# A change to a kernel

A Trainium2 kernel in raw Bass. Each change is traced through the code before it is run; then its result is given, and at the end why.

## The inputs

From the reference program:

~~~python
kernel_name = 'mk_prb_d2_jaxref_r8_3b51f5'
~~~

The reference program's inputs, by name, type and shape:

~~~text
L0_attn_x: float32 [1, 2048, 128]
L0_attn_gamma: float32 [128]
L0_attn_w_q: float32 [128, 1024]
L0_attn_w_kv: float32 [128, 2048]
L0_attn_null_kv: float32 [16, 4, 64]
L0_attn_q_scale: float32 [64]
L0_attn_k_scale: float32 [64]
L0_attn_w_out: float32 [1024, 128]
L0_ffn_ln_g: float32 [128]
L0_ffn_ln_b: float32 [128]
L0_ffn_Wr: float32 [128, 7]
L0_ffn_W1: float32 [7, 128, 512]
L0_ffn_W3: float32 [7, 128, 512]
L0_ffn_W2: float32 [7, 512, 128]
L0_ffn_W1s: float32 [128, 512]
L0_ffn_W3s: float32 [128, 512]
L0_ffn_W2s: float32 [512, 128]
L1_attn_W_q: float32 [128, 128]
L1_attn_b_q: float32 [128]
L1_attn_W_k: float32 [128, 128]
L1_attn_b_k: float32 [128]
L1_attn_W_v: float32 [128, 128]
L1_attn_b_v: float32 [128]
L1_attn_W_o: float32 [128, 128]
L1_attn_b_o: float32 [128]
L1_ffn_Wg: float32 [128, 8]
L1_ffn_W1: float32 [8, 128, 512]
L1_ffn_b1: float32 [8, 512]
L1_ffn_W2: float32 [8, 512, 128]
L1_ffn_b2: float32 [8, 128]
~~~

## The kernel

This version passes the check below. Parts that the changes do not touch are left out, as marked.

~~~python
from contextlib import ExitStack
from dataclasses import dataclass
import numpy as np
import concourse.bass as bass
from concourse import mybir
ALU = mybir.AluOpType
ACT = mybir.ActivationFunctionType
F32 = mybir.dt.float32
F16 = mybir.dt.float16
BF16 = mybir.dt.bfloat16
U32 = mybir.dt.uint32
I32 = mybir.dt.int32
AX_X = mybir.AxisListType.X
P = 128
# ... lines 15 to 17 left out
QW = 512
NQB = T // QW
TPQ = QW // P
# ... lines 21 to 43 left out
HPG1 = 4
GROUPS = H1 // HPG1
# ... lines 46 to 95 left out
def prepare(nc, mem, layer, dram, parts=None):
    routed = E - 1 if layer == 0 else E
    capacity = CAP0 if layer == 0 else CAP1
    with ExitStack() as ctx:
        def sb(name, shape, dt=F32):
            return ctx.enter_context(nc.sbuf_tensor(f"{name}_{layer}", shape, dt))
        def sem(name):
            return ctx.enter_context(nc.semaphore(f"{name}_{layer}"))
# ... lines 104 to 120 left out
        before = sb("before", [P, 2 * NT, E])
# ... lines 122 to 379 left out
        def _(pool):
# ... lines 381 to 385 left out
            if layer == 1:
                pool.memset(mem.values_all[:, :, :, :, :], 1.0).then_inc(values_set, 1)
# ... lines 388 to 393 left out
        def _(act):
# ... lines 395 to 402 left out
            act.activation(small[:, 7, :], small[:, 6, :], ACT.Exp).then_inc(exp_ready, 1)
            if layer == 1:
                act.activation(soft[:, :, :], soft[:, :, :], ACT.Exp).then_inc(exp_ready, 1)
                act.wait_ge(raw_ready, NT)
                act.wait_ge(values_set, 1)
                for a in range(HPG1):
                    v = raw[:, :, 2 * P:3 * P].rearrange("p t (g a d) -> p g t a d", a=HPG1, d=DH1)
                    act.copy(mem.values_all[:, :, :, a, 0:DH1], v[:, :, :, a, :])
                for n in range(2 * PARTS):
                    for half in range(2):
                        u = 2 * n + half
                        act.wait_ge(parts_turned, u + 1)
                        act.copy(part_t[:, n, 2 * QW * half:2 * QW * (half + 1)], ps_t[u % 3]).then_inc(parts_read, 1)
# ... lines 416 to 418 left out
        def _(pe):
# ... lines 420 to 437 left out
            if layer == 1:
# ... lines 439 to 446 left out
                for n in range(2 * PARTS):
                    pe.wait_ge(parts_ready, n + 1)
                    for half in range(2):
                        u = 2 * n + half
                        if u >= 3:
                            pe.wait_ge(parts_read, u - 2)
                        for j in range(NT // 2):
                            mm = pe.transpose(ps_t[u % 3][:, P * j:P * j + P],
                                              part[:, n // PARTS, n % PARTS, NT // 2 * half + j, :], mem.ident_h[:, :])
# ... lines 456 to 481 left out
def experts(nc, mem, layer, dram, beside=None):
    with ExitStack() as ctx:
        def sb(name, shape, dt=F32):
            return ctx.enter_context(nc.sbuf_tensor(f"f_{name}_{layer}", shape, dt))
        def sem(name):
            return ctx.enter_context(nc.semaphore(f"f_{name}_{layer}"))
        def banks(name, n):
            return [ctx.enter_context(nc.psum_tensor(f"f_{name}{k}_{layer}", [P, QW], F32)) for k in range(n)]
# ... lines 490 to 708 left out
                                    ([(result[b][0:odd, whole:whole + 1, :], ps_y[b][0:odd, P * whole:P * whole + D])] if odd else [])):
                    ins = dve.tensor_copy(here.rearrange("p c d -> p (c d)"), there)
                ins.then_inc(y_read, 1)
            def add_shared(q):
                dve.wait_ge(down_done, q + 1)
                acc = mem.acc[:, TPQ * q:TPQ * q + TPQ, :].rearrange("p t d -> p (t d)")
                dve.tensor_tensor(acc, ps_y[q % 2][:, :], acc, ALU.add).then_inc(y_read, 1)
            def step(i, blocks):
                places = places_of(i, blocks) if is_along(i) else None
                def along(count):
                    for _ in range(count if places else 0):
                        beside.vector(dve, next(places), units)
                for n in range(blocks):
                    g = i * step_blocks + n
                    for f in range(FC):
                        if f == 1 and is_block(g + 1):
                            turn_x(g + 1, (n + 1) % 2)
                        if gated:
                            gate_unit(n % 2, width, f, g * FC + (shared * FC + f + 1))
                        along(1 if f != 1 or n == 0 else 1 + TPQ)
                        if f == FC - 1 and n > 0:
                            take((n - 1) % 2, g + shared, i * (per * row_dmas) + ((n - 1) // 2 + 1) * row_dmas)
                along(TPQ)
                take((blocks - 1) % 2, g + (shared + 1), i * (per * row_dmas) + ((blocks - 1) // 2 + 1) * row_dmas)
            if beside:
                beside.clear(dve)
            dve.memset(result[0][:, 0, 0:1], 0.0).then_inc(y_read, 2)
            dve.memset(result[0][:, 0, 1:2], 0.0).then_inc(stored[0], row_dmas)
            dve.memset(result[1][:, 0, 0:1], 0.0).then_inc(stored[1], row_dmas)
            for q in range(shared):
                for f in range(FC):
                    gate_unit(q % 2, QW, f, FC * q + f + 1)
                    if f == FC - 1 and q > 0:
                        add_shared(q - 1)
            if gated:
                add_shared(NQB - 1)
            turn_x(0, 0)
            run(dve, step)
SLOTS0 = [(qb, kb) for qb in range(NQB) for kb in range(TPQ * qb + TPQ)]
NS0 = len(SLOTS0)
KT0 = NT + 1
ENDS0 = [SLOTS0.index((qb, TPQ * qb + TPQ - 1)) for qb in range(NQB)]
LATE0 = [c for c in range(NCH) if CHUNKS[c][0] >= NT - TPQ]
EARLY0 = [[c for c in range(NCH) if CHUNKS[c][0] // TPQ == qb] for qb in range(NQB - 1)]
QK_UNITS0 = NT // 2
V_UNITS0 = (KT0 + TPQ - 1) // TPQ
WINDOW = 32
WPC = QW // WINDOW
NW = NULLS + T // WINDOW
TAB_W = KT0 + NQB * NW
NPROB = 4
RING0 = 3
PAIR_LOADS0 = 4
ZEROED0 = 12
NEWTON = 3
NEWTON_STEPS = 3 + 3 * NEWTON
EARLY_AT0 = {0: (20, 23), 1: (24, 31), 2: (31, NS0 - 1)}
MAX_AT0 = [[("late", c) for c in part] for part in spread(LATE0, 0, len(LATE0) - 1, NS0)]
for qb0, (begin, end) in EARLY_AT0.items():
    for slot0, part0 in enumerate(spread(EARLY0[qb0], begin, end, NS0)):
        MAX_AT0[slot0] += [("early", c) for c in part0]
NULLS_AT0 = len(LATE0) + 4
class Ahead0:
    def __init__(self, qk):
        self.qk = {qk + u: u for u in range(QK_UNITS0)}
        self.square = {qk + 2 * g + 2: g for g in range(NQB)}
        self.sum = {qk + 2 * g + 3: g for g in range(NQB)}
        self.newton = {qk + 2 * NQB + 2 + k: (k,) for k in range(NEWTON + 1)}
        self.norm = {qk + 2 * NQB + NEWTON + 3 + g: g for g in range(NQB)}
# ... lines 778 to 784 stand in the diff
V_AT0 = {2 + u: u for u in range(V_UNITS0)}
TRANS_AT0 = {2 * g + 1: g for g in range(NQB)}
def raws0(first, last, x):
    if x >= 2 or last:
        return []
    if first and x == 0:
        return [(1, FIRST0), (2, AFTER_FIRST0)]
    return [(x + 2, NEXT0)]
NEG_AT0 = {len(LATE0) - 1: (0, NQB - 1)} | {end: (1, qb) for qb, (_, end) in EARLY_AT0.items()}
TURN_AT0 = {1: (0, 2), 17: (0, NQB - 1), 25: (1, 0), 33: (1, 1)}
DEN_AT0 = {(end + 2) % NS0: qb for qb, end in enumerate(ENDS0)}
TAKE_AT0 = {(end + 3) % NS0: qb for qb, end in enumerate(ENDS0)}
INVERT_AT0 = {(end + 4) % NS0: qb for qb, end in enumerate(ENDS0)}
SPREAD_AT0 = {(end + 5) % NS0: qb for qb, end in enumerate(ENDS0)}
SCALE_AT0 = {(end + 6) % NS0: qb for qb, end in enumerate(ENDS0)}
OUT_AT0 = {(end + 7) % NS0: qb for qb, end in enumerate(ENDS0)}
TAIL0 = 8
@dataclass
class Unit:
    kind: str
    what: tuple
    at: int
    num: int
    acts: bool
    nth: int
    free: tuple
class Ring0:
    def __init__(self, last=None):
        self.at, self.counts = 0, [0, 0]
        self.last = list(last or [None] * RING0)
    def put(self, kind, what, acts=False):
        bank = self.at % RING0
        unit = Unit(kind, what, self.at, sum(self.counts), acts, self.counts[acts], self.last[bank])
        self.last[bank] = (acts, unit.nth)
        self.at += 1
        self.counts[acts] += 1
        return unit
    def skip(self):
        self.at += 1
    def carried(self):
        assert self.at % RING0 == 0
        return [(acts, nth - self.counts[acts]) for acts, nth in self.last]
def mask_half(mem, a, h, start, stop):
    rows = slice(P // 2 * a, P // 2 * a + P // 2)
    if a != h:
        return mem.swapped[rows, 0:P], mem.swapped[rows, P + start:P + stop]
    if start < P:
        return mem.ident_b[rows, :], mem.mask_qb[rows, start:stop]
    return mem.ident_b[rows, :], mem.mask_kb[rows, start - P:stop - P]
def mask_queries(pe, mem, blocks):
    for h in range(2):
        lo, last = P // 2 * h, []
        for a in range(2):
            select, mask = mask_half(mem, a, h, lo, P)
            last.append(pe.matmul(blocks[a][:, lo:P], select, mask, start=False, stop=h == 1))
    return last
def mask_keys(pe, mem, blocks, lo, hi):
    for h in range(2):
        end = min(hi, P + P // 2) if h == 0 else hi
        for a in range(2):
            select, mask = mask_half(mem, a, h, P + lo, P + end)
            mm = pe.matmul(blocks[a][:, 0:end - lo], select, mask, start=False, stop=h == 1)
    return mm
HALF_LOADS0 = 6
def prologue0():
    ring = Ring0()
    out = [ring.put("qk", (0, u), True) for u in range(QK_UNITS0)]
    out += [ring.put("v", (0, u), True) for u in range(V_UNITS0)]
    out += [ring.put("trans", (0, k, g)) for g in range(NQB) for k in range(2)]
    out += [ring.put("nulls", (0, a)) for a in range(2)]
    for qb in range(NQB - 1):
# ... lines 856 to 932 left out
def attention0(nc, mem, dram):
    with ExitStack() as ctx:
        def sb(name, shape, dt=F32):
            return ctx.enter_context(nc.sbuf_tensor(f"a0_{name}", shape, dt))
        def sem(name):
            return ctx.enter_context(nc.semaphore(f"a0_{name}"))
# ... lines 939 to 944 left out
        newton = sb("newton", [P, 2, NT * 4])
# ... lines 946 to 953 left out
        prob = sb("prob", [P, NPROB, 2, QW])
# ... lines 955 to 968 left out
        ps_st = [ctx.enter_context(nc.psum_tensor(f"a0_st{k}", [P, 2, QW], F32)) for k in range(2)]
        ps_ot = ctx.enter_context(nc.psum_tensor("a0_ot", [P, QW], F32))
# ... lines 971 to 996 left out
        newton_step = sem("newton_step")
# ... lines 998 to 1087 left out
        def _(pe):
# ... lines 1089 to 1092 left out
            def put(unit, base, pair, i):
# ... lines 1094 to 1140 left out
                elif kind == "den":
                    x, qb = what
                    end = ENDS0[qb]
                    pe.wait_ge(added, i * (2 * NS0) + NS0 * x + end + 1 - (NS0 if qb == NQB - 1 else 0))
                    pe.wait_ge(exp_done, i * (2 * NS0) + NS0 * x + end + 1 - (NS0 if qb == NQB - 1 else 0))
                    buf, c0 = end % NPROB, first_col0(0, TPQ - 1)
                    for a in range(2):
                        pe.matmul(bank[64 * a:64 * a + 64, :], ones[:, :], prob_sum[:, qb % 2, a, :], start=True, stop=False)
                    for a in range(2):
                        pe.matmul(bank[64 * a:64 * a + 64, QW - NULLS:QW], ones[:, :], prob[:, buf, a, 0:NULLS],
                                  start=False, stop=False)
                    for a in range(2):
                        mm = pe.matmul(bank[64 * a:64 * a + 64, c0:QW], ones[:, :], prob[:, buf, a, c0:QW],
# ... lines 1154 to 1164 left out
            def scores(x, s):
                qb, kb = SLOTS0[s]
                st = ps_st[s % 2]
                r = kb - TPQ * qb
                c0 = first_col0(qb, kb)
# ... lines 1170 to 1182 left out
                mm = products(kb, c0, slice(QW * qb + c0, QW * qb + QW), r >= 0)
                if r >= 0:
                    skip = NULLS if r == 0 else 0
                    mm = masked(c0, skip, P - skip)
# ... lines 1187 to 1190 left out
            def weighted(x, s):
                qb, kb = SLOTS0[s]
                c0 = first_col0(qb, kb)
                end = kb == TPQ * qb + TPQ - 1
                if end:
                    for a in range(2):
                        pe.matmul(ps_ot[64 * a:64 * a + 64, QW - NULLS:QW], values[x][:, kb + 1, a, :],
                                  prob[:, s % NPROB, a, 0:NULLS], start=False, stop=False)
                for a in range(2):
                    mm = pe.matmul(ps_ot[64 * a:64 * a + 64, c0:QW], values[x][:, kb, a, :], prob[:, s % NPROB, a, c0:QW],
# ... lines 1201 to 1237 left out
        def _(act):
            def take_out(qb, slots, count):
# ... lines 1240 to 1242 left out
                act.activation(out_raw[qb % 2][:, :], ps_ot[:, :], ACT.Copy).then_inc(ot_read, 1)
# ... lines 1244 to 1270 left out
            def step(i, first=False, last=False):
                base = base0(i)
                for n, x, s, one, two in slots0(first, last)[0]:
# ... lines 1274 to 1277 left out
                    if x < 2:
                        qb, kb = SLOTS0[s]
                        c0, r = first_col0(qb, kb), kb - TPQ * qb
                        act.wait_ge(st_full, slots + 1)
                        if n >= NPROB or not first:
                            act.wait_ge(pv_done, slots - NPROB + 1)
                            act.wait_ge(added, slots - NPROB + 1)
                        for a in range(2):
                            at = r + TPQ * (NQB - 1)
                            e = act.activation(prob[:, s % NPROB, a, c0:QW], ps_st[s % 2][:, a, c0:QW], ACT.Exp,
                                               bias=table[x][:, a, at:at + 1])
                            if r == TPQ - 1:
                                e = act.activation(prob[:, s % NPROB, a, 0:NULLS], ps_st[s % 2][:, a, 0:NULLS], ACT.Exp,
                                                   bias=table[x][:, a, at + 1:at + 2])
                        e.then_inc(exp_done, 1)
                    for unit in one + two:
                        if unit.kind == "den":
                            take(unit, base, i * (2 * NQB) + outs_before(*unit.what))
                        elif unit.acts or unit.kind == "trans":
                            take(unit, base)
                    for pair, at in raws0(first, last, x):
                        if s in at.square:
                            g = at.square[s]
                            taken = place0("qk", (pair, 2 * g + 1), first, last).nth + 1
                            squares(2 * i + pair, g, base[2] + taken)
            act.wait_ge(zeroed, ZEROED0)
            for unit in prologue0()[0]:
                if unit.acts or unit.kind == "trans":
                    take(unit, (0, 0, 0))
                    if unit.kind == "qk" and unit.what[1] % 2 == 1:
                        squares(0, unit.what[1] // 2, unit.nth + 1)
            step(0, first=True)
            with act.Fori(1, PAIRS // 2 - 1) as i:
                step(i)
            step(PAIRS // 2 - 1, last=True)
        @block.gpsimd
        def _(pool):
            def add(i, n, x, s, first, last):
                qb, kb = SLOTS0[s]
                r, c0 = kb - TPQ * qb, first_col0(qb, kb)
                slots = i * (2 * NS0) + n
                into = prob_sum[:, qb % 2, :, :]
                here = prob[:, s % NPROB, :, :]
                if kb == 0 or r == TPQ - 1:
                    return
                pool.wait_ge(exp_done, slots + 1)
                if kb == 1:
                    if qb >= 2 or x == 1 or not first:
                        pool.wait_ge(pv_done, slots - s + ENDS0[(qb + 2) % NQB] + 1 - (NS0 if qb < 2 else 0))
                    before = prob[:, (s - 1) % NPROB, :, :]
                    if c0 > 0:
                        pool.tensor_tensor(into[:, :, 0:c0], before[:, :, 0:c0],
                                           ones[:, 0:1].unsqueeze(1).to_broadcast([P, 2, c0]), ALU.mult)
                    pool.tensor_tensor(into[:, :, c0:QW], before[:, :, c0:QW], here[:, :, c0:QW],
                                       ALU.add).then_inc(added, 2)
                else:
                    pool.wait_ge(added, slots)
                    pool.tensor_tensor(into[:, :, c0:QW], into[:, :, c0:QW], here[:, :, c0:QW],
                                       ALU.add).then_inc(added, 2 if r == TPQ - 2 else 1)
            def normalise(pair, g):
                rows = raw[:, TPQ * g:TPQ * g + TPQ, :].rearrange("p t (g d) -> p t g d", d=DH0)
                r = rnorm[:, 4 * TPQ * g:4 * TPQ * (g + 1)].rearrange("p (t g) -> p t g", g=4)
                pool.wait_ge(newton_step, pair * NEWTON_STEPS + NEWTON_STEPS)
                pool.tensor_tensor(rows, rows, r.unsqueeze(3).to_broadcast([P, TPQ, 4, DH0]), ALU.mult).then_inc(qn_done, 1)
            def scale_out(qb, count):
                pool.wait_ge(rden_loaded, 32 * count + 32)
                pool.wait_ge(ot_read, count + 1)
                pool.tensor_tensor(out_t[:, :], out_raw[qb % 2][:, :], rden[:, :], ALU.mult).then_inc(scaled, 1)
# ... lines 1346 to 1351 stand in the diff
                        scale_out(SCALE_AT0[s], i * (2 * NQB) + outs_before(x, SCALE_AT0[s]))
                    ahead = 2 if s == ENDS0[3] else 1
                    if x < 2 and x + ahead < (2 if last else 4) and not (first and x + ahead < 3):
                        for g in POOL_NORM0.get(s, ()):
                            normalise(2 * i + x + ahead, g)
            link = chain(pool, zeroed)
            link(pool.memset(ones[:, :], 1.0))
            link(pool.memset(k_shift[:, :], 0.0))
            for a in range(2):
                link(pool.memset(k_shift[64 * a:64 * a + 1, :], 1.0))
            for x in range(2):
                link(pool.memset(q_shift[x][:, :], 0.0))
                link(pool.memset(k_hi[x][:, KW:P * KT0], 0.0))
                link(pool.memset(k_lo[x][:, KW:P * KT0], 0.0))
                link(pool.memset(values[x][:, NT, :, :], 0.0))
            for c in range(CHOICES):
                pool.indirect_dma_start(back[c // NT][:, c % NT, :], None, mem.expert_out[0][:, :],
                                        bass.IndirectOffsetOnAxis(ap=mem.slot_from[0][:, c:c + 1], axis=0)).then_inc(gathered, 16)
            pool.wait_ge(gathered, 16 * CHOICES)
            for k in range(2):
                weights = mem.weights[0][:, NT * k:NT * k + NT].unsqueeze(2).to_broadcast([P, NT, D])
                pool.tensor_tensor(back[k][:, :, :], back[k][:, :, :], weights, ALU.mult).then_inc(combined, 1)
            for k in range(2):
                pool.wait_ge(combined, k + 2)
                pool.tensor_tensor(mem.acc[:, :, :], mem.acc[:, :, :], back[k][:, :, :], ALU.add).then_inc(combined, 1)
            step(0, first=True)
            with pool.Fori(1, PAIRS // 2 - 1) as i:
                step(i)
            step(PAIRS // 2 - 1, last=True)
        @block.vector
        def _(dve):
            def take(unit, base, pair, i):
                kind, what, bank = unit.kind, unit.what, bank_of(unit)
                dve.wait_ge(ring_full, base[0] + unit.num + 1)
                if kind == "nulls":
                    a = what[1]
                    dve.tensor_copy(maxima[:, :, a, :, 0:NULLS],
                                    bank[:, 0:NULLS * NT].rearrange("p (q j n) -> p q j n", q=NQB, j=TPQ)).then_inc(done_v, 1)
                elif kind == "max":
                    x, a, c = what
                    qt, n, lo, hi = CHUNKS[c]
                    at, count = NULLS + WPC * n, (hi - lo) // WINDOW
                    dve.reduce_max(maxima[:, qt // TPQ, a, qt % TPQ, at:at + count],
                                   bank[:, 0:hi - lo].rearrange("p (w k) -> p w k", k=WINDOW), AX_X).then_inc(done_v, 1)
                elif kind == "trans":
                    x, k, g = what
                    (hi, lo), at = (((q_hi, q_lo), 0), ((k_hi, k_lo), NULLS))[k]
                    cols = slice(at + QW * g, at + QW * g + QW)
                    dve.wait_ge(hi_done, pair * (2 * NQB) + 2 * g + k + 1)
                    dve.scalar_tensor_tensor(out=lo[x % 2][:, cols], in0=bank[:, :], scalar=mem.scales[:, k:k + 1],
                                             in1=hi[x % 2][:, cols], op0=ALU.mult, op1=ALU.subtract).then_inc(done_v, 1)
                elif kind == "turn":
                    qb = what[1]
                    if not (isinstance(pair, int) and pair == 0 and qb < 2):
                        dve.wait_ge(row_loaded[(qb + 2) % NQB], 32 * pair + (32 if qb >= 2 else 0))
                    dve.tensor_copy(max_row[qb % 2][:, :], bank[:, :].bitcast(F16)[0:2 * TPQ, 0:P]).then_inc(done_v, 1)
                elif kind == "out":
                    qb = what[1]
                    acc = mem.acc[:, TPQ * qb:TPQ * qb + TPQ, :].rearrange("p t d -> p (t d)")
                    dve.tensor_tensor(acc, bank[:, :], acc, ALU.add).then_inc(done_v, 1)
            def negate(x, qb, pair, done):
                dve.wait_ge(done_v, done)
                count = NULLS + WPC * (qb + 1)
                at = KT0 + NW * qb
                lift = table[x][:, :, at:at + count].unsqueeze(2).to_broadcast([P, 2, TPQ, count])
                dve.tensor_tensor(level[:, :, :, 0:count], maxima[:, qb, :, :, 0:count], lift, ALU.add).then_inc(neg_step, 1)
                dve.wait_ge(neg_step, pair * NQB + qb + 1)
                dve.reduce_max(neg_max[:, :], level[:, :, :, 0:count].rearrange("p a j n -> p (a j) n"), AX_X,
# ... lines 1420 to 1424 left out
            def inverse_roots(pair, part):
                done = 3 * part
                def link(ins):
                    nonlocal done
                    done += 1
                    ins.then_inc(newton_step, 1)
                    dve.wait_ge(newton_step, pair * NEWTON_STEPS + done)
                half, square = newton[:, 0, :], newton[:, 1, :]
                if part == 0:
# ... lines 1434 to 1438 left out
                    dve.tensor_scalar(half, ssq[:, :], -0.5, None, ALU.mult)
                    link(dve.tensor_scalar(rnorm[:, :].bitcast(I32), square.bitcast(I32), -1.0, float(0x5F3759DF), ALU.mult, ALU.add))
                else:
                    link(dve.tensor_tensor(square, rnorm[:, :], rnorm[:, :], ALU.mult))
                    link(dve.tensor_tensor(square, square, half, ALU.mult))
# ... lines 1444 to 1454 left out
            def step(i, first=False, last=False):
                base = base0(i)
                for n, x, s, one, two in slots0(first, last)[0]:
# ... lines 1458 to 1474 left out
                    for pair, at in raws0(first, last, x):
                        if s in at.sum:
                            sums(2 * i + pair, at.sum[s])
                        for part in at.newton.get(s, ()):
                            inverse_roots(2 * i + pair, part)
                        if at is not NEXT0 and s in at.norm:
# ... lines 1481 to 1502 left out
SLOTS1 = [(qb, kt) for qb in range(NQB) for kt in range(TPQ * qb + TPQ)]
NS1 = len(SLOTS1)
ENDS1 = [SLOTS1.index((qb, TPQ * qb + TPQ - 1)) for qb in range(NQB)]
LAST_QB = NQB - 1
ALL1 = GROUPS * NS1
# ... lines 1508 to 1512 left out
TURN_AT1 = {(s1 + 1) % NS1: (ahead1 if s1 + 1 < NS1 else ahead1 - 1, qb1) for s1, (ahead1, qb1) in NEG_AT1.items()}
# ... lines 1514 to 1521 left out
GROUP_LOADS = HPG1 * HEAD_LOADS1
# ... lines 1523 to 1531 left out
def slots1():
    at, out = TURNS_BEFORE1, []
    for n in range(ALL1 + TAIL1):
        g, s = divmod(n, NS1)
# ... lines 1536 to 1540 left out
        at += HPG1 if chunk else 0
# ... lines 1542 to 1546 left out
        for qb, end in enumerate(ENDS1):
            whose, j = divmod(n - end - OUT_AFTER1, NS1)
# ... lines 1549 to 1551 left out
            for kind, after in (("trans", TRANS_AFTER1), ("proj", PROJ_AFTER1)):
                if n - end - after == NS1 * (GROUPS - 1):
# ... lines 1554 to 1561 left out
def attention1(nc, mem, dram, out, parts):
    with ExitStack() as outer:
        values_all = mem.values_all
        own = first_memory1(outer, nc)
        experts(nc, mem, 1, dram, FirstMaxima(own, dram, parts))
        attend1(nc, mem, dram, out, parts, values_all, own)
def first_memory1(ctx, nc):
# ... lines 1569 to 1573 left out
    own.fold = ctx.enter_context(nc.sbuf_tensor("a1_fold", [P, HPG1 * FOLD1], F32))
    own.maxima = ctx.enter_context(nc.sbuf_tensor("a1_maxima", [P, NQB, HPG1, TPQ, NQB], F32))
# ... lines 1576 to 1586 left out
def load_operands1(sp, own, parts, x, g):
    for a in range(HPG1):
        features = slice(DH1 * (HPG1 * g + a), DH1 * (HPG1 * g + a) + DH1)
# ... lines 1590 to 1592 left out
        sp.dma_start(own.qs[x][at:at + 2 * DH1, :],
                     parts[0, 0:1, features, :].to_broadcast([2, DH1, T])).then_inc(own.loaded[x], 16)
        sp.dma_start(own.ks[x][at:at + 2 * DH1, :], parts[1, 0:2, features, :]).then_inc(own.loaded[x], 16)
        at += 2 * DH1
        sp.dma_start(own.qs[x][at:at + DH1, :], parts[0, 1, features, :]).then_inc(own.loaded[x], 16)
        sp.dma_start(own.ks[x][at:at + DH1, :], parts[1, 0, features, :]).then_inc(own.loaded[x], 16)
def rows_of(a):
    return slice(32 * a, 32 * a + ROWS1)
def quarter(mem, a, h, lo, hi):
    table, rows = mem.turned_tables[(h - a) % HPG1], slice(32 * a, 32 * a + 32)
    return table[rows, 0:P], table[rows, lo:hi]
def max_heads1(pe, mem, own, x, c, heads, banks, full, done, free):
    qt, _, lo, hi = CHUNKS[c]
    diag = hi == P * (qt + 1)
    for a, bank, before in zip(heads, banks, free):
        if before is not None:
            pe.wait_ge(done, before)
        mm = pe.matmul(bank[:, 0:hi - lo], own.qs[x][rows_of(a), P * qt:P * qt + P], own.ks[x][rows_of(a), lo:hi],
                       start=True, stop=not diag)
        if not diag:
            mm.then_inc(full, 1)
    if diag:
        for h in range(4):
            for a, bank in zip(heads, banks):
                select, mask = quarter(mem, a, h, P + 32 * h, 2 * P)
                mm = pe.matmul(bank[:, hi - lo - P + 32 * h:hi - lo], select, mask, start=False, stop=h == 3)
                if h == 3:
                    mm.then_inc(full, 1)
def max_reduce1(dve, own, a, c, bank, full, wanted, done):
    qt, n, lo, hi = CHUNKS[c]
    dve.wait_ge(full, wanted)
    dve.reduce_max(own.maxima[:, qt // TPQ, a, qt % TPQ, n:n + 1], bank[:, 0:hi - lo], AX_X).then_inc(done, 1)
class FirstMaxima:
    def __init__(self, own, dram, parts):
        self.own, self.dram, self.parts = own, dram, parts
    def gpsimd(self, pool):
        set_units1(pool, self.own, 1)
    def clear(self, dve):
        set_units1(dve, self.own, 0)
        dve.memset(self.own.zero_row[:, :].bitcast(F32), 0.0).then_inc(self.own.zeroed[0], 1)
    def sync(self, sp, x):
        if x == 0:
            sp.dma_start(self.own.fold[:, :], self.dram["fold"]).then_inc(self.own.fixed_loaded, 16)
            sp.dma_start(self.own.w_out[:, :], self.dram["w_out1"]).then_inc(self.own.fixed_loaded, 16)
        sp.wait_ge(self.own.zeroed[x], 3 - x)
        load_operands1(sp, self.own, self.parts, x, x)
    def pairs(self, unit, units):
        every = [(n, c, half) for n, c in enumerate(EARLY1) for half in range(2)]
        return every[len(every) * unit // units:len(every) * (unit + 1) // units]
    def tensor(self, pe, mem, unit, units):
        own = self.own
        if unit == 0:
            pe.wait_ge(own.loaded[0], 16 * GROUP_LOADS)
        for n, c, half in self.pairs(unit, units):
            a = 2 * half
            before = HPG1 * n + a
            max_heads1(pe, mem, own, 0, c, (a, a + 1), own.ps_mx, own.mx_full, own.mx_done,
                       (before - 1, before) if before > 0 else (None, None))
    def vector(self, dve, unit, units):
        own = self.own
        for n, c, half in self.pairs(unit, units):
            for a in (2 * half, 2 * half + 1):
                max_reduce1(dve, own, a, c, own.ps_mx[a % 2], own.mx_full, HPG1 * n + a + 1, own.mx_done)
def attend1(nc, mem, dram, out, parts, values_all, own):
    with ExitStack() as ctx:
        def sb(name, shape, dt=F32):
            return ctx.enter_context(nc.sbuf_tensor(f"a1_{name}", shape, dt))
        def sem(name):
# ... lines 1661 to 1666 stand in the diff
        normed = sb("normed", [P, TPQ, D])
        normed_t = sb("normed_t", [P, QW])
        neg_wide = sb("neg_wide", [P, HPG1 * TPQ])
        neg_max = sb("neg_max", [P, HPG1 * TPQ], F16)
        max_row = [sb(f"max_row{k}", [HPG1 * TPQ, P], F16) for k in range(2)]
        back = sb("back", [P, CHOICES, D])
# ... lines 1673 to 1678 stand in the diff
        st_full = sem("st_full")
        exp_done = sem("exp_done")
        pv_done = sem("pv_done")
        ot_read = sem("ot_read")
        neg_step = sem("neg_step")
        neg_ready = sem("neg_ready")
        ring_full = sem("ring_full")
        ring_done = sem("ring_done")
        row_loaded = [sem(f"row_loaded{qb}") for qb in range(NQB)]
        fin_step = sem("fin_step")
        norm_ready = sem("norm_ready")
        stored = sem("stored")
        block = ctx.enter_context(nc.Block())
        def bank_of(at):
            return ring[at % RING1]
# ... lines 1694 to 1699 stand in the diff
        def _(sp):
            def turn_row(g, qb, done):
                sp.wait_ge(ring_done, done)
                for a in range(HPG1):
                    sp.dma_start(qs[g % 2][32 * a:32 * a + 1, QW * qb:QW * qb + QW].rearrange("o (t p) -> o t p", p=P),
                                 max_row[qb % 2][TPQ * a:TPQ * a + TPQ, :]).then_inc(row_loaded[qb], 16)
            for qb in range(TURNS_BEFORE1):
                turn_row(0, qb, qb + 1)
            for slot in slots1():
                for kind, (g, qb), at in slot.others:
                    if kind == "turn":
                        turn_row(g, qb, at + 1)
                    if kind == "proj":
                        sp.wait_ge(ring_done, at + 1)
                        sp.dma_start(out[QW * qb:QW * qb + QW, :].rearrange("(t p) d -> p t d", p=P),
                                     mem.acc[:, TPQ * qb:TPQ * qb + TPQ, :]).then_inc(stored, 16)
                if slot.s == 0 and 1 <= slot.g < GROUPS - 1:
                    sp.wait_ge(exp_done, 2 * NS1 * slot.g)
                    load_operands1(sp, own, parts, (slot.g + 1) % 2, slot.g + 1)
# ... lines 1719 to 1724 stand in the diff
                                        bass.IndirectOffsetOnAxis(ap=mem.slot_from[1][:, c:c + 1], axis=0)).then_inc(gathered, 16)
            pool.wait_ge(gathered, 16 * CHOICES)
            weights = mem.weights[1][:, :].unsqueeze(2).to_broadcast([P, CHOICES, D])
            pool.tensor_tensor(back[:, :, :], back[:, :, :], weights, ALU.mult).then_inc(combined, 1)
            for k in range(2):
                pool.wait_ge(combined, k + 1)
                pool.tensor_tensor(mem.acc[:, :, :], mem.acc[:, :, :], back[:, NT * k:NT * k + NT, :],
                                   ALU.add).then_inc(combined, 1)
        @block.tensor
        def _(pe):
            turned_at = {}
            def wait_bank(at):
                if at >= RING1:
                    pe.wait_ge(ring_done, at - RING1 + 1)
            def turn(g, qb, at):
                pe.wait_ge(neg_ready, nth_block(g, qb) + 1)
                wait_bank(at)
                pe.transpose(bank_of(at)[:, :].bitcast(F16)[0:HPG1 * TPQ, 0:P], neg_max[:, :],
                             mem.ident_h[:, :]).then_inc(ring_full, 1)
            def maxima_of(chunk, half):
                g, c, at = chunk
                places = range(at + 2 * half, at + 2 * half + 2)
                max_heads1(pe, mem, own, g % 2, c, MAX_ORDER1[2 * half:2 * half + 2], [bank_of(p) for p in places],
                           ring_full, ring_done, [p - RING1 + 1 if p >= RING1 else None for p in places])
            def scores(g, s, half):
                (qb, kt), c0 = SLOTS1[s], first_col(s)
                diag = kt >= TPQ * qb
                two = (2 * half, 2 * half + 1)
                for a in two:
                    mm = pe.matmul(ps_st[half][:, a % 2, :], ks[g % 2][rows_of(a), P * kt:P * kt + P],
                                   qs[g % 2][rows_of(a), QW * qb:QW * qb + QW], start=True, stop=not diag)
                for h in range(4 if diag else 0):
                    for a in two:
                        wide = 32 * h + 32
                        select, mask = quarter(mem, a, h, 3 * P, 3 * P + wide)
                        mm = pe.matmul(ps_st[half][:, a % 2, c0:c0 + wide], select, mask, start=False, stop=h == 3)
# ... lines 1761 to 1772 stand in the diff
                bank = bank_of(at)
                if kind == "turn":
                    turn(g, qb, at)
                    return
                wait_bank(at)
                if kind == "out":
                    block, j = divmod(qb, TPQ)
                    pe.wait_ge(ot_read, nth_block(g, block) + 1)
                    mm = pe.matmul(bank[:, 0:HPG1 * FOLD1], sums[:, block % 2, P * j:P * j + P], own.fold[:, :],
                                   start=True, stop=True)
                elif kind == "trans":
                    pe.wait_ge(norm_ready, qb + 1)
                    turned_at[qb] = at
                    for j in range(TPQ):
                        mm = pe.transpose(bank[:, P * j:P * j + P], normed[:, j, :], mem.ident[:, :])
                elif kind == "proj":
                    pe.wait_ge(ring_done, turned_at[qb] + 1)
                    for j in range(TPQ):
                        mm = pe.matmul(bank[:, P * j:P * j + P], normed_t[:, P * j:P * j + P], own.w_out[:, :],
                                       start=True, stop=True)
                mm.then_inc(ring_full, 1)
            pe.wait_ge(own.fixed_loaded, 32)
            for qb in range(TURNS_BEFORE1):
                turn(0, qb, qb)
            for slot in slots1():
                n, g, s = slot.n, slot.g, slot.s
                if slot.chunk:
                    buffer, c, _ = slot.chunk
                    if buffer != g and c == EARLY1[0]:
                        pe.wait_ge(loaded[buffer % 2], 16 * GROUP_LOADS * (buffer // 2 + 1))
                    maxima_of(slot.chunk, 0)
                if n < ALL1:
                    if s == 0:
                        pe.wait_ge(loaded[g % 2], 16 * GROUP_LOADS * (g // 2 + 1))
                    if SLOTS1[s][1] == 0:
                        pe.wait_ge(row_loaded[SLOTS1[s][0]], 16 * HPG1 * (g + 1))
                    for half in range(2):
                        if n >= 1:
                            pe.wait_ge(exp_done, 2 * n - 1 + half)
                        scores(g, s, half)
                if slot.chunk:
                    maxima_of(slot.chunk, 1)
                for kind, (whose, qb), at in slot.others:
                    unit(kind, whose, qb, at)
                if 1 <= n <= ALL1:
                    weighted(n - 1)
        @block.scalar
        def _(act):
# ... lines 1821 to 1833 stand in the diff
            take_out(ALL1, LAST_QB)
        @block.vector
        def _(dve):
            def negate(g, qb, done_sem, all_done):
                dve.wait_ge(done_sem, all_done)
                view = maxima[:, qb, :, :, 0:qb + 1].rearrange("p a j c -> p (a j) c")
                dve.reduce_max(neg_wide[:, :], view, AX_X, negate=True).then_inc(neg_step, 1)
                dve.wait_ge(neg_step, nth_block(g, qb) + 1)
                dve.tensor_scalar(neg_max[:, :], neg_wide[:, :], 1.0 / SHIFT_UNIT1, None, ALU.mult).then_inc(neg_ready, 1)
            def turn(g, qb, at):
                dve.wait_ge(ring_full, at + 1)
                two_ago = nth_block(g, qb) - 2
                if two_ago >= 0:
                    dve.wait_ge(row_loaded[two_ago % NQB], 16 * HPG1 * (two_ago // NQB + 1))
                dve.tensor_copy(max_row[qb % 2][:, :], bank_of(at)[:, :].bitcast(F16)[0:HPG1 * TPQ, 0:P]).then_inc(ring_done, 1)
            def normalise(qb, taken):
                dve.wait_ge(ring_done, taken)
                tiles = slice(TPQ * qb, TPQ * qb + TPQ)
                view = heads[:, tiles, :].rearrange("p t (h f) -> p t h f", f=FOLD1)
                dve.reciprocal(rden[:, :, :], view[:, :, :, DH1]).then_inc(fin_step, 1)
                dve.wait_ge(fin_step, qb + 1)
                dve.tensor_tensor(normed[:, :, :].rearrange("p t (h f) -> p t h f", f=DH1), view[:, :, :, 0:DH1],
                                  rden[:, :, :].unsqueeze(3).to_broadcast([P, TPQ, H1, DH1]), ALU.mult).then_inc(norm_ready, 1)
            def unit(kind, g, qb, at):
                if kind == "turn":
                    turn(g, qb, at)
                    return
                bank = bank_of(at)
                dve.wait_ge(ring_full, at + 1)
                if kind == "out":
                    wide = HPG1 * FOLD1
                    dve.tensor_copy(heads[:, qb, wide * g:wide * g + wide], bank[:, 0:wide]).then_inc(ring_done, 1)
                    if g == GROUPS - 1 and qb % TPQ == TPQ - 1:
                        normalise(qb // TPQ, at + 1)
                elif kind == "trans":
                    dve.tensor_copy(normed_t[:, :], bank[:, :]).then_inc(ring_done, 1)
                elif kind == "proj":
                    acc = mem.acc[:, TPQ * qb:TPQ * qb + TPQ, :].rearrange("p t d -> p (t d)")
                    if qb == 0:
                        dve.wait_ge(combined, 3)
                    dve.tensor_tensor(acc, acc, bank[:, :], ALU.add).then_inc(ring_done, 1)
            for qb in range(TURNS_BEFORE1):
                negate(0, qb, own.mx_done, HPG1 * len(EARLY1))
                turn(0, qb, qb)
            for slot in slots1():
                if slot.chunk:
                    _, c, at = slot.chunk
                    for p, a in enumerate(MAX_ORDER1):
                        max_reduce1(dve, own, a, c, bank_of(at + p), ring_full, at + p + 1, ring_done)
                    if slot.s in NEG_AT1:
                        ahead, qb = NEG_AT1[slot.s]
                        negate(slot.g + ahead, qb, ring_done, at + HPG1)
                for kind, (whose, qb), at in slot.others:
                    unit(kind, whose, qb, at)
def build(nc, dram, out, phases="0af1AFs"):
    mem = Memory()
    with ExitStack() as ctx:
        def sb(name, shape, dt=F32):
            return ctx.enter_context(nc.sbuf_tensor(name, shape, dt))
        mem.acc = sb("acc", [P, NT, D])
        mem.y = sb("y", [P, NT, D])
        mem.hT = sb("hT", [P, T])
        mem.yaT = sb("yaT", [P, KW])
        mem.vecs = sb("vecs", [P, 3])
        mem.slot_to = [sb(f"slot_to{n}", [P, CHOICES], U32) for n in range(2)]
        mem.slot_from = [sb(f"slot_from{n}", [P, CHOICES], U32) for n in range(2)]
        mem.weights = [sb(f"weights{n}", [P, CHOICES]) for n in range(2)]
        mem.expert_in = [nc.dram_tensor(f"expert_in{n}", (SLOTS[n] + 2 * T, D), F32).ap() for n in range(2)]
        mem.expert_out = [nc.dram_tensor(f"expert_out{n}", (SLOTS[n], D), F32).ap() for n in range(2)]
# ... lines 1903 to 1932 left out
        mem.values_all = sb("values_all", [P, GROUPS, NT, HPG1, 32])
# ... lines 1934 to 1941 left out
def constants():
# ... lines 1943 to 1967 left out
    fold = np.zeros((P, HPG1 * FOLD1), f)
    for a in range(HPG1):
# ... lines 1970 to 2018 left out
~~~

## The check

Each version is built for the chip and then run in the instruction-level simulator with its race detector on. The run must end, and the outputs must be finite and agree with the reference within bounds. A version can fail by a data race, a semaphore race, a deadlock, NaN or inf, wrong values, a read of memory that it has not written, or a refusal by the build. The simulator fills memory that was never written with NaN and refuses most reads of bytes that still belong to an earlier tile.

## Change 1, to the kernel above

~~~diff
--- before.py
+++ after.py
@@ -778,7 +778,7 @@
 FIRST0 = Ahead0(0)
 AFTER_FIRST0 = Ahead0(19)
 NEXT0 = Ahead0(9)
-NEXT0.newton = {ENDS0[2]: (0, 1), ENDS0[2] + 1: (2, 3)}
+NEXT0.newton = {ENDS0[2]: (0,), ENDS0[2] + 1: (1, 2, 3)}
 POOL_NORM0 = {ENDS0[3]: (0, 1), ENDS0[0]: (2, 3)}
 FIRST_V_AT0 = {QK_UNITS0 + u: u for u in range(V_UNITS0)}
 FIRST_TRANS_AT0 = {15 + g: g for g in range(NQB)}
@@ -1346,6 +1346,8 @@
             def step(i, first=False, last=False):
                 for n in range(2 * NS0 + (TAIL0 if last else 0)):
                     x, s = divmod(n, NS0)
+                    if s == ENDS0[2] + 2 and x + 2 < (2 if last else 4) and not (first and x == 0):
+                        pool.wait_ge(newton_step, (2 * i + x + 2) * NEWTON_STEPS + NEWTON_STEPS)
                     if x < 2:
                         add(i, n, x, s, first, last)
                     if s in SCALE_AT0 and is_born(x, SCALE_AT0[s], first):
@@ -1661,6 +1663,7 @@
             return ctx.enter_context(nc.semaphore(f"a1_{name}"))
         qs, ks, maxima = own.qs, own.ks, own.maxima
         prob = sb("prob", [P, 2, HPG1, QW])
+        prob_diag = sb("prob_diag", [P, TPQ - 1, HPG1, QW])
         sums = sb("sums", [P, 2, QW])
         heads = sb("heads", [P, NT, H1 * FOLD1])
         rden = sb("rden", [P, TPQ, H1])
@@ -1673,6 +1676,7 @@
         ps_st = [ctx.enter_context(nc.psum_tensor(f"a1_st{k}", [P, 2, QW], F32)) for k in range(2)]
         ps_ot = ctx.enter_context(nc.psum_tensor("a1_ot", [P, QW], F32))
         ring = own.ps_mx + [ctx.enter_context(nc.psum_tensor("a1_mx2", [P, QW], F32))]
+        left_zero = sem("left_zero")
         gathered = sem("gathered")
         combined = sem("combined")
         loaded = own.loaded
@@ -1694,6 +1698,10 @@
         def first_col(s):
             qb, kt = SLOTS1[s]
             return max(P * (kt - TPQ * qb), 0)
+        def prob_of(n):
+            qb, kt = SLOTS1[n % NS1]
+            r = kt - TPQ * qb
+            return prob_diag[:, r - 1, :, :] if r > 0 else prob[:, n % 2, :, :]
         def nth_block(g, qb):
             return NQB * g + qb
         @block.sync
@@ -1719,6 +1727,7 @@
             sp.wait_ge(stored, 16 * NQB)
         @block.gpsimd
         def _(pool):
+            pool.memset(prob_diag[:, :, :, :], 0.0).then_inc(left_zero, 1)
             for c in range(CHOICES):
                 pool.wait_ge(exp_done, 2 * (GATHER_FROM1 + GATHER_EVERY1 * c))
                 pool.indirect_dma_start(back[:, c, :], None, mem.expert_out[1][:, :],
@@ -1761,12 +1770,12 @@
                 mm.then_inc(st_full, 1)
             def weighted(m):
                 g, s = divmod(m, NS1)
-                (qb, kt), c0 = SLOTS1[s], first_col(s)
+                qb, kt = SLOTS1[s]
                 pe.wait_ge(exp_done, 2 * m + 2)
                 if kt == 0 and m > 0:
                     pe.wait_ge(ot_read, nth_block(g, qb))
                 for a in range(HPG1):
-                    mm = pe.matmul(ps_ot[32 * a:32 * a + 32, c0:QW], values_all[:, g, kt, a, :], prob[:, m % 2, a, c0:QW],
+                    mm = pe.matmul(ps_ot[32 * a:32 * a + 32, :], values_all[:, g, kt, a, :], prob_of(m)[:, a, :],
                                    start=kt == 0, stop=kt == TPQ * qb + TPQ - 1)
                 mm.then_inc(pv_done, 1)
             def unit(kind, g, qb, at):
@@ -1821,13 +1830,14 @@
             def take_out(n, qb):
                 act.wait_ge(pv_done, n)
                 act.activation(sums[:, qb % 2, :], ps_ot[:, :], ACT.Copy).then_inc(ot_read, 1)
+            act.wait_ge(left_zero, 1)
             for n in range(ALL1):
                 (qb, kt), c0 = SLOTS1[n % NS1], first_col(n % NS1)
                 for half in range(2):
                     act.wait_ge(st_full, 2 * n + half + 1)
                     if half == 0 and n >= 2:
                         act.wait_ge(pv_done, n - 1)
-                    act.activation(prob[:, n % 2, 2 * half:2 * half + 2, c0:QW], ps_st[half][:, :, c0:QW], ACT.Exp,
+                    act.activation(prob_of(n)[:, 2 * half:2 * half + 2, c0:QW], ps_st[half][:, :, c0:QW], ACT.Exp,
                                    scale=SCALE1).then_inc(exp_done, 1)
                 if kt == 0 and n > 0:
                     take_out(n, (qb - 1) % NQB)
~~~

### Trace

1. The diff, in order.
   - `NEXT0.newton`: part 1 moves from slot `ENDS0[2]` to `ENDS0[2] + 1`. Touches `rnorm`, `newton`, `newton_step` on the Vector queue.
   - Pool `step` in `attention0`: a new wait on `newton_step` at `s == ENDS0[2] + 2`.
   - `attend1`: new SBUF tensor `prob_diag` `[P, TPQ - 1, HPG1, QW]` and semaphore `left_zero`.
   - `prob_of(n)` picks `prob_diag[:, r - 1]` for r > 0, else `prob[:, n % 2]`.
   - Pool memsets `prob_diag` and increments `left_zero`; ACT waits for it before its loop.
   - `weighted` multiplies all QW columns into `ps_ot`; the exp writes `prob_of(n)[..., c0:QW]`.

2. Constants. TPQ = 512/128 = 4. `ENDS0[3]` and the three `EARLY_AT0` entries for `range(NQB - 1)` give NQB = 4. Slots per qb are 4, 8, 12, 16, so NS0 = NS1 = 40 and `ENDS0` = 3, 11, 23, 39. NEWTON_STEPS = 3 + 9 = 12.

3. Newton regrouping. NEXT0 has qk = 9, so its sums fall at 12, 14, 16, 18. Part 0 is at slot 23 and parts 1, 2, 3 at slot 24. `for part in at.newton.get(s, ())` keeps them ascending. Each part starts at `done = 3 * part`, so its waits within the pair run to 3, 6, 9, 12. Does part 1 lose an ordering by leaving slot 23? Its linked instructions carry `ins.then_inc(newton_step, 1)` followed by a wait for that value, and part 0 ended behind its last link. Vector work that falls between leaves `rnorm` to the same chain. Parts of the chain are left out, but their text does not change. The order holds.

4. The new Pool wait: which pair does it name, and is that pair ever computed? The value is `(2 * i + x + 2) * 12 + 12`.
   - First step, x = 0: excluded, and there `raws0` gives pair 2 by AFTER_FIRST0.
   - First step, x = 1: pair 3, value 48. `raws0` returns `(x + 2, NEXT0)` = pair 3. Pairs 0, 1, 2 contribute 36, and pair 3 reaches 48 at Vector slot 24.
   - Middle step i = 1: x = 0 names pair 4, value 60; x = 1 names pair 5, value 72. NEXT0 supplies both.
   - Last step: `x + 2 < 2` is false, and in the 8-slot tail s stays below 25.
   The guard agrees with the producer on every trip.

5. Can that wait close a cycle? Pool stops before `add` of slot 25. Slot 24 is qb = 3, kb = 0, where `add` returns without an increment, so `added` stands at 24 in pair-relative terms: kb == 1 adds 2 and r == 2 adds 2, making up for the two skipped slots. Exp of slot n waits `added >= n - 3`: exp 27 wants 24 and passes; exp 28 wants 25 and blocks. The Vector engine must reach slot 24. Units there need PE and ACT near slot 24, which pass. The qb = 2 `den` at slot 25 wants `added` = end + 1 = 24, also met. Pool's `scale_out` before that is at slot 17 and its normalise at slot 3, both already issued; the next scale is at 29. Thus nothing printed that Vector needs by slot 24 comes from Pool slot 25 or later. No cycle appears.

6. Could the added wait be a semaphore race? Only the Vector chain increments `newton_step`, and each increment is waited for before the next linked instruction. Pool only waits, with the same value form as `normalise`. A single ordered source meets it.

7. `prob_diag` size: 3 * 4 * 512 * 4 = 24576 bytes per partition. Does it fit? Large tensors named in this phase include `acc`, `y`, `hT` at 8 KiB each, `values_all` 8 KiB per group, `prob` 16 KiB, `back` about 16 KiB, `sums` 4 KiB, `normed` and `normed_t` 4 KiB. Several declarations are left out, so the total cannot be formed. The printed part leaves a good margin under the roughly 208 KiB usable that the Trainium skill gives, and experts' own tensors close with their ExitStack before `attend1` starts.

8. Who writes columns 0:c0 of `prob_diag` before PE reads them? `pool.memset(prob_diag[:, :, :, :], 0.0).then_inc(left_zero, 1)` covers all three buffers. `act.wait_ge(left_zero, 1)` stands before the first exp. PE waits `exp_done >= 2 * m + 2`; that increment comes from an ACT instruction behind the wait. So memset, ACT and PE are chained. The memset is SBUF only, legal on Pool, and ACT writes no part of the buffer before it.

9. Do zeros survive? Buffer r - 1 is written only at slots with that r, where c0 = 128 * r: 128, 256, 384 for r = 1, 2, 3. `first_col` and `prob_of` use the same r. Columns 0:c0 are never written again. Each exp covers c0:QW for two heads, and both halves cover four heads.

10. Reuse of buffers. Exp at n waits `pv_done >= n - 1`, meaning weighted 0..n - 2 are complete. For r = 1 the closest reuse is s = 37 to the next group's s = 1, distance 4; qb 0 to qb 1 is s = 1 to s = 5, also 4. For `prob`, the previous use of a parity is n - 2 or earlier: slot 4 (qb 1, kt 0) follows slot 0, with slots 1 to 3 elsewhere. No write meets a pending read.

11. `ps_ot` arithmetic. At kt = 0, r is 0 or negative, so `start=True` writes all 512 columns of quadrant a. Later matmuls now accumulate all 512 instead of c0:512; bits are set there already. The added terms are 0 times `values_all`, which Pool filled with 1.0 and ACT overwrote with values in `prepare`, so no NaN comes from unwritten bytes. Each output is one 2 KiB bank, quadrant 32a. Shapes: stationary `[128, 32]`, moving `[128, 512]`, output `[32, 512]`. The Trainium skill allows 512 moving columns. For r = 0, c0 = 0 and exp writes all of `prob`. Sums are unchanged.

12. Bank hazards. `take_out` still waits `pv_done >= n` before reading `ps_ot`, and `weighted` with kt == 0 still waits `ot_read`. Slot 4: ACT issues exp 4, then waits pv_done 4 (weighted 0 to 3); PE's weighted(4) waits ot_read 1. This ordering also covers the wider accumulation.

13. Pool neighbours: after the memset come the `exp_done` waits and gathers. ACT's new wait needs only the memset from Pool, which Pool issues first with no wait before it, so that wait forms no loop.

14. Weighing. No fault was found on any printed path. The riskiest new access is PE's read of `prob_diag` columns 0:c0, closed by `act.wait_ge(left_zero, 1)` ahead of the exps PE waits for. What remains open is the space total and the left-out PE and Vector waits around slot 24. The forecast is a pass.

Verdict before the run: it passes the check (chance of passing: 88 in 100).

### Result

The version passed the check. It also gave the right result on a Trainium2 chip.

## Why change 1 passed

A near version deadlocked:

~~~text
DeadlockException: Deadlock detected!
simulate(): machine quiescent with 54 timeline(s) still parked — deadlock:
  core 0 I-10911: parked on SemWait { wait: SyncWait { sync_type: semaphore, id: 164, ant_name: Some("a0_newton_step"), wait_mode: sem_ge_imm, wait_value: Some(36), wait_reg: None }, receive_overhead_ns: 8 }
  core 0 I-12165: parked on SemWait { wait: SyncWait { sync_type: semaphore, id: 146, ant_name: Some("a0_ring_full"), wait_mode: sem_ge_imm, wait_value: Some(167), wait_reg: None }, receive_overhead_ns: 7 }
[cut]
~~~

From that version to this one:

~~~diff
--- before.py
+++ after.py
@@ -1347,5 +1347,5 @@
                 for n in range(2 * NS0 + (TAIL0 if last else 0)):
                     x, s = divmod(n, NS0)
-                    if s == ENDS0[2] + 2 and x + 2 < (2 if last else 4):
+                    if s == ENDS0[2] + 2 and x + 2 < (2 if last else 4) and not (first and x == 0):
                         pool.wait_ge(newton_step, (2 * i + x + 2) * NEWTON_STEPS + NEWTON_STEPS)
                     if x < 2:
~~~

The easiest place to break was the new Pool wait in the first step, kept right by `and not (first and x == 0)`. There `raws0` pairs the name 2 with `AFTER_FIRST0`, not `NEXT0`. `Ahead0(19)` puts Newton parts 0 to 3 at `qk + 2 * NQB + 2 + k` = slots 29 to 32, while the wait stands at slot `ENDS0[2] + 2` = 25.

Without the guard Pool waits there for (0 + 0 + 2) * 12 + 12 = 36, the value printed for `a0_newton_step`. Pool has then brought `added` to 24. The exp of slot 28 wants `slots - NPROB + 1` = 25, so ACT stops and Vector likely cannot reach slot 32. The parked `a0_ring_full` wait for 167 is likely the Vector queue, which reads that semaphore in `take`; the message does not name its engine.

Where the wait remains, `NEXT0` finishes Newton at slot 24, before anything needs Pool's slot 25. The rule, from the code and the message: a wait may not name an increment that itself depends on later work of the waiting engine.

In `attend1`, the full memset and `act.wait_ge(left_zero, 1)` keep the widened product on written zeros.

The trace in hindsight. The forecast was right. Steps 4 and 5 decided it: the guard matches the producers, and `added` = 24 lets exp 27 pass while Vector needs only slot 24. Step 4 recorded the exclusion without computing that the Newton parts of `AFTER_FIRST0` end at slot 32, so the trap the guard removes was not followed, and step 14 ranked `prob_diag` as riskier.

Step 10 is false in "qb 0 to qb 1 is s = 1 to s = 5, also 4": qb 1 starts at slot 4 and r = 1 means kt = 5, so the slot is 9 and the distance 8. The smallest distance stays 4, from 37 to 41.

Step 7's margin was a guess over left-out declarations, and steps 3 and 5 leaned on left-out lines; the pass settles those doubts for this build and run.

To carry over. When a wait for another engine's result is added inside a pipelined step, compute the producer's slot separately for the first, middle and last steps. Then check that the producer can get there without later work of the waiting engine.
